# Transformer block with self- and cross-attention and a product-key expert layer

A Trainium2 kernel in raw Bass, and a series of changes to it. Each change is traced through the code, then its result is given.

The kernel runs self- and cross-attention over 8 batches, a layer norm over all 1792 tokens, and then a layer of retrieved experts with 8 heads. In the expert part, TensorE projects queries and matches them with the keys, VectorE picks the best eight per token, and the gather queue fetches expert rows into a ring of slots. VectorE reduces each row against the token, ScalarE applies the activation and builds diagonal matrices, and TensorE sums the weighted rows in PSUM for VectorE to add to `acc`. TensorE, VectorE and ScalarE run the stages of later heads, listed in `PE_STEPS`, `DVE_STEPS` and `ACT_STEPS`, between the tiles of the current head. Counting semaphores order the queues, and drains order dependent VectorE instructions.

## The inputs

The reference program's inputs, by name, type and shape:

~~~text
x: float32 [8, 224, 512]
ctx_1024: float32 [8, 750, 512]
mask_1x1xSxS2_fk0: float32 [1, 1, 224, 750]
L0_attn_qkv_w: float32 [1536, 512]
L0_attn_proj_w: float32 [512, 512]
L0_attn_proj_b: float32 [512]
L0_attn_curvature: float32 [1, 4, 1, 1]
L0_xattn_Wq: float32 [512, 512]
L0_xattn_bq: float32 [512]
L0_xattn_Wk: float32 [512, 512]
L0_xattn_bk: float32 [512]
L0_xattn_Wv: float32 [512, 512]
L0_xattn_bv: float32 [512]
L0_xattn_Wo: float32 [512, 512]
L0_xattn_bo: float32 [512]
L0_ffn_w_q: float32 [512, 2048]
L0_ffn_bn_gamma: float32 [2048]
L0_ffn_bn_beta: float32 [2048]
L0_ffn_keys: float32 [8, 128, 2, 128]
L0_ffn_down_embed: float32 [16384, 512]
L0_ffn_up_embed: float32 [16384, 512]
~~~

## The kernel

This version passes the check below. Parts that the changes do not touch are left out, as marked.

~~~python
from contextlib import ExitStack
import concourse.bass as bass
from concourse import mybir
F32 = mybir.dt.float32
U32 = mybir.dt.uint32
ALU = mybir.AluOpType
ACT = mybir.ActivationFunctionType
AX_X = mybir.AxisListType.X
B, S, D = 8, 224, 512
SC = 750
H, HD = 16, 32
N_SDPA, N_HYP, N_COS = 6, 4, 6
N_DOT = N_SDPA + N_COS
HEADS = (*range(N_SDPA), *range(N_SDPA + N_HYP, H), *range(N_SDPA, N_SDPA + N_HYP))
P = 128
KC = D // P
TT = 112
NT = S // TT
CT, NC = 125, SC // 125
HC = SC // 2
HB = 3 * TT
NU = NT * H
HYW = TT + S
LN_EPS = 1e-5
NEG = -3.0e38
SQRT_HD = float(HD) ** 0.5
def spread(ap, axis, n):
    ap = ap.unsqueeze(axis)
    shape = list(ap.shape)
    shape[axis] = n
    return ap.to_broadcast(shape)
class Steps:
    def __init__(self, sem, per):
        self.sem, self.per = sem, per
    def at(self, b, n):
        return b * self.per + n
def self_units():
    return ([(t, h) for t in range(NT) for h in range(N_DOT)]
            + [(t, h) for t in range(NT) for h in range(N_DOT, H)])
UNITS = self_units()
N_SDOT = NT * N_DOT
V_SELF, V_FROM = 4, 5
ROOT_AT, LN_AT = 8, 13
RECIP_AT = 15
def build_attention(nc, a, x2_dram):
    with ExitStack() as ctx:
        def sb(name, shape, dt=F32):
            return ctx.enter_context(nc.sbuf_tensor(name, shape, dt))
        def psum(name, shape):
            return ctx.enter_context(nc.psum_tensor(name, shape, F32))
        def sem(name):
            return ctx.enter_context(nc.semaphore(name))
        def steps(name, per):
            return Steps(sem(name), per)
# ... lines 55 to 116 left out
        def hyp_part(blocks, t, hh):
            return blocks[:, t:2 * t + 1, hh * TT:(hh + 1) * TT]
        def by_tile(ap):
            return ap.rearrange("p (k n) -> p k n", n=TT)
# ... lines 121 to 183 left out
        def head_rows_of(h):
            return slice(HD * (h % 4), HD * (h % 4 + 1))
        def out_t(t, h):
            return ps_o[t][HD * (h % 4):HD * (h % 4 + 1), (h // 4) * TT:(h // 4 + 1) * TT]
# ... lines 188 to 190 left out
        def batch_of(view, b):
            return view[bass.ds(b, 1)].rearrange("o p t d -> (o p) t d")
        block = ctx.enter_context(nc.Block())
        @block.sync
        def _(sp):
            def weight(dst, src, loaded):
                sp.dma_start(dst[:], src.rearrange("(c p) n -> p c n", p=P)).then_inc(loaded, 16)
            sp.dma_start(x_in[:], batch_of(x_v, 0)).then_inc(x_loaded.sem, 16)
            weight(w_k, a["wk"], w_k_in)
            sp.dma_start(ctx_t[:], batch_of(ctx_v, 0)).then_inc(ctx_loaded.sem, 16)
            weight(w_qkv, a["w_qkv_t"], w_qkv_in)
            for dst, src in ((w_v, "wv"), (w_proj, "w_proj_t"), (w_q, "wq"), (w_o, "wo")):
                weight(dst, a[src], weights_in)
            with sp.Fori(0, B - 1) as b:
                sp.wait_ge(xb_ready.sem, xb_ready.at(b, 1))
                sp.wait_ge(xn_ready.sem, xn_ready.at(b, NT))
                sp.dma_start(x_in[:], batch_of(x_v, b + 1)).then_inc(x_loaded.sem, 16)
                sp.wait_ge(v_done.sem, v_done.at(b, NC))
                sp.dma_start(ctx_t[:], batch_of(ctx_v, b + 1)).then_inc(ctx_loaded.sem, 16)
        @block.tensor
        def _(pe):
            def k_group(b, g, n):
                c, part = g // 2, g % 2
                for kc in range(KC):
                    mm = nc.tensor.matmul(bank[n % 4][:, 0:HC], w_k[:, kc, c * P:(c + 1) * P],
                                          ctx_t[:, kc, part * HC:(part + 1) * HC],
                                          start=(kc == 0), stop=(kc == KC - 1))
                mm.then_inc(k_done.sem, 1)
            def act_transpose(b, t):
                for c in range(KC):
                    mm = nc.tensor.transpose(ps_t[t][:, c * TT:(c + 1) * TT], x_n[:, t, c * P:(c + 1) * P],
                                             ident[0:TT, 0:TT])
                mm.then_inc(act_tr.sem, 1)
            def spread_sums(b, k):
                pe.wait_ge(inv_ready.sem, inv_ready.at(b, k + 1))
                for t in range(NT):
                    for c in range(KC):
                        mm = nc.tensor.matmul(ps_t[t][:, c * TT:(c + 1) * TT], head_rows[:, t * KC + c, :], inv_sum[:],
                                              start=True, stop=True)
                    mm.then_inc(inv_spread_done.sem, 1)
            def project(out, w, t, done):
                for kc in range(KC):
                    mm = nc.tensor.matmul(out[0:TT, :], act_t[:, kc, t * TT:(t + 1) * TT], w[:, kc, :],
                                          start=(kc == 0), stop=(kc == KC - 1))
                mm.then_inc(done.sem, 1)
# ... lines 236 to 248 left out
            with pe.Fori(0, B) as b:
# ... lines 250 to 301 left out
                def scores(u):
# ... lines 303 to 309 left out
                    nc.tensor.matmul(bank[u % 2][0:TT, 0:nk], q_t[rows, h // 4, t * TT:(t + 1) * TT],
                                     keys_t[rows, h // 4, 0:nk], start=True, stop=True).then_inc(s_done.sem, 1)
                def turn(u):
                    t, h = UNITS[u]
                    pe.wait_ge(p_ready.sem, p_ready.at(b, u + 1))
                    if u >= 2:
                        pe.wait_ge(pt_ready.sem, pt_ready.at(b, u - 1))
                    for j in range(t + 1):
                        mm = nc.tensor.transpose(ps_t[u % 2][0:TT, j * TT:(j + 1) * TT],
                                                 prob[:, u % 3, j * TT:(j + 1) * TT], ident[0:TT, 0:TT])
                    mm.then_inc(p_tr.sem, 1)
                def weigh(u):
                    t, h = UNITS[u]
                    pe.wait_ge(pt_ready.sem, pt_ready.at(b, u + 1))
                    for j in range(t + 1):
                        mm = nc.tensor.matmul(out_t(t, h), v_s[:, j, h * HD:(h + 1) * HD],
                                              prob_t[0:TT, u % 2, j * TT:(j + 1) * TT], start=(j == 0), stop=(j == t))
                    mm.then_inc(pv_done.sem, 1)
# ... lines 328 to 405 left out
        def _(dve):
# ... lines 407 to 419 left out
            def norm(b, src, k):
# ... lines 421 to 429 left out
                for t in range(NT):
                    nc.vector.tensor_scalar(x_n[:, t, :], src[:, t, :], mean_var[:, t, 0:1], rstd[:, t:t + 1],
                                            ALU.subtract, ALU.mult).then_inc(xn_ready.sem, 1)
            def act_out(b, k, t):
                dve.wait_ge(act_tr.sem, act_tr.at(b, NT * k + t + 1))
                nc.vector.tensor_copy(act_t[:, :, t * TT:(t + 1) * TT],
                                      ps_t[t][:, 0:KC * TT].rearrange("p (c n) -> p c n", c=KC))\
                    .then_inc(act_ready.sem, 1)
            def v_out(b, j):
                dve.wait_ge(v_done.sem, v_done.at(b, j + 1))
                nc.vector.tensor_tensor(v_c[:, j, :], bank[2 + j % 2][0:CT, :], bv[0:CT, :], ALU.add)\
                    .then_inc(v_ready.sem, 1)
            def inverses(b, k):
                dve.wait_ge(sum_tr.sem, sum_tr.at(b, k + 1))
                nc.vector.reciprocal(inv_sum[:], ps_t[0][0:NU, 0:TT]).then_inc(inv_ready.sem, 1)
            def outputs(b, k):
                for t in range(NT):
                    dve.wait_ge(inv_spread_done.sem, inv_spread_done.at(b, NT * k + t + 1))
                    nc.vector.tensor_copy(inv_spread[:, t, :], ps_t[t][:, 0:KC * TT])
                nc.vector.drain()
                for t in range(NT):
                    nc.vector.tensor_tensor(act_t[:, :, t * TT:(t + 1) * TT],
                                            ps_o[t][:, 0:KC * TT].rearrange("p (c n) -> p c n", c=KC),
                                            inv_spread[:, t, :].rearrange("p (c n) -> p c n", c=KC), ALU.mult)\
                        .then_inc(act_ready.sem, 1)
            with dve.Fori(0, B) as b:
# ... lines 456 to 475 left out
                for r in range(2 * NT):
                    dve.wait_ge(sq_ready.sem, sq_ready.at(b, r + 1))
                    nc.vector.tensor_reduce(sums[:, r, :], squares[:, r % 2, :].rearrange("p (h d) -> p h d", d=HD),
                                            AX_X, ALU.add).then_inc(sq_used.sem, 1)
                nc.vector.drain()
                nc.vector.tensor_tensor(sums[:], sums[:], spread(norm_add[:], 1, 2 * NT), ALU.add)\
# ... lines 482 to 509 left out
                def shift(u):
# ... lines 511 to 520 left out
                    nc.vector.tensor_tensor_reduce(by_tile(neg_s[:, u % 3, 0:nk]), src,
                                                   by_tile(causal[:, off:off + nk]), -1.0, 3.4e38,
                                                   ALU.add, ALU.min, neg_max[:, u:u + 1]).then_inc(s_shifted.sem, 1)
                def turned(u):
                    t, h = UNITS[u]
                    nk = (t + 1) * TT
                    dve.wait_ge(p_tr.sem, p_tr.at(b, u + 1))
                    if u >= 2:
                        dve.wait_ge(pv_done.sem, pv_done.at(b, u - 1))
                    nc.vector.tensor_copy(prob_t[0:TT, u % 2, 0:nk], ps_t[u % 2][0:TT, 0:nk])\
                        .then_inc(pt_ready.sem, 1)
# ... lines 532 to 571 left out
                def masked(u):
                    t = u // H
                    dve.wait_ge(cs_done.sem, cs_done.at(b, u + 1))
                    if u >= 6:
                        dve.wait_ge(cp_tr.sem, cp_tr.at(b, 2 * (u - 6) + 2))
                    nc.vector.scalar_tensor_tensor(ring[:, u % 6, :].rearrange("p (i n) -> p i n", i=2),
                                                   ps_s[u % 2][0:TT, :, 0:HC], 1.0 / SQRT_HD,
                                                   mask[:, t, :].rearrange("p (i n) -> p i n", i=2),
                                                   ALU.mult, ALU.mult).then_inc(cs_masked.sem, 1)
                def shifted(u):
                    t = u // H
                    dve.wait_ge(cs_masked.sem, cs_masked.at(b, u + 1))
                    dve.sem_inc(passed_dve, 1)
                    nc.vector.tensor_tensor_reduce(ring[:, u % 6, :], ring[:, u % 6, :], mask_bias[:, t, :], -1.0, 3.4e38,
                                                   ALU.add, ALU.min, neg_max[:, u:u + 1]).then_inc(cs_shifted.sem, 1)
                for u in range(NU):
                    masked(u)
# ... lines 589 to 609 left out
            def k_out(b, g, n):
                act.wait_ge(k_done.sem, k_done.at(b, g + 1))
                c, part = g // 2, g % 2
                nc.scalar.activation(k_t[:, c, part * HC:(part + 1) * HC], bank[n % 4][:, 0:HC], ACT.Identity,
                                     bias=bk[:, c:c + 1]).then_inc(k_ready.sem, 1)
# ... lines 615 to 660 left out
                def cross_exp(u):
                    act.wait_ge(cs_shifted.sem, cs_shifted.at(b, u + 1))
                    nc.scalar.activation(ring[:, u % 6, :], ring[:, u % 6, :], ACT.Exp, bias=neg_max[:, u:u + 1],
                                         scale=-1.0, accum_out=row_sum[:, u:u + 1]).then_inc(cp_ready.sem, 1)
                def cross_turned(u):
                    for i in range(2):
                        act.wait_ge(cp_tr.sem, cp_tr.at(b, 2 * u + i + 1))
                        if u >= 2 and i == 0:
                            act.wait_ge(cpv_done.sem, cpv_done.at(b, u // 2))
                        nc.scalar.copy(prob_t[0:CT, u % 2, i * HB:(i + 1) * HB], ps_t[i][0:CT, 0:HB])\
                            .then_inc(cpt_ready.sem, 1)
# ... lines 672 to 679 left out
        @block.gpsimd
        def _(pool):
            nc.gpsimd.memset(ident[:], 0.0)
            nc.gpsimd.memset(head_rows[:], 0.0)
            nc.gpsimd.memset(causal[:], 0.0).then_inc(pool_consts, 1)
            pool.wait_ge(pool_consts, 1)
            nc.gpsimd.affine_select(out=ident[:], in_=ident[:], compare_op=ALU.not_equal, fill=1.0, base=0,
                                    pattern=[[-1, P]], channel_multiplier=1).then_inc(pool_consts, 1)
            nc.gpsimd.affine_select(out=head_rows[:].rearrange("r k (g d) -> r k g d", d=HD),
                                    in_=head_rows[:].rearrange("r k (g d) -> r k g d", d=HD),
                                    compare_op=ALU.not_equal, fill=1.0, base=0,
                                    pattern=[[-4, NT * KC], [-1, 4], [0, HD]], channel_multiplier=1)
            nc.gpsimd.affine_select(out=causal[:, 0:TT], in_=causal[:, 0:TT], compare_op=ALU.is_ge, fill=NEG, base=0,
                                    pattern=[[-1, TT]], channel_multiplier=1)
            nc.gpsimd.affine_select(out=causal[:, TT:], in_=causal[:, TT:], compare_op=ALU.is_ge, fill=NEG, base=TT,
                                    pattern=[[-1, S]], channel_multiplier=1).then_inc(pool_consts, 1)
            pool.wait_ge(consts, 2)
            with pool.Fori(0, B) as b:
                def root(k):
                    pool.wait_ge(var_ready.sem, var_ready.at(b, k + 1))
                    nc.gpsimd.tensor_tensor(rstd[:], var_eps[:], minus_half[:], ALU.pow).then_inc(rstd_ready.sem, 1)
                root(0)
                nc.gpsimd.tensor_tensor(x_b[:], x_in[:], spread(proj_b[0:TT, :], 1, NT), ALU.add)\
                    .then_inc(xb_ready.sem, 1)
                for r in range(2 * NT):
                    pool.wait_ge(rot_parts.sem, rot_parts.at(b, r + 1))
                    nc.gpsimd.tensor_tensor(qk[:, r, 0:D], rot_a[:, r % 2, :], rot_b[:, r % 2, :], ALU.add)\
                        .then_inc(rot_ready.sem, 1)
                    pool.wait_ge(rot_ready.sem, rot_ready.at(b, r + 1))
                    if r >= 2:
                        pool.wait_ge(sq_used.sem, sq_used.at(b, r - 1))
                    heads = qk[:, r, N_SDPA * HD:D]
                    nc.gpsimd.tensor_tensor(squares[:, r % 2, :], heads, heads, ALU.mult).then_inc(sq_ready.sem, 1)
                pool.wait_ge(arg_ready.sem, arg_ready.at(b, N_HYP * NT))
                pool.sem_inc(passed_pool, 1)
                nc.gpsimd.tensor_scalar(hyp, arg, 1.0, None, ALU.add).then_inc(arg1_ready.sem, 1)
                pool.wait_ge(hyp_root_ready.sem, hyp_root_ready.at(b, 1))
                nc.gpsimd.tensor_tensor(hyp, hyp, arg, ALU.add).then_inc(hyp_sum_ready.sem, 1)
                pool.wait_ge(hyp_ln_ready.sem, hyp_ln_ready.at(b, 1))
                pool.sem_inc(passed_pool, 1)
                for hh in range(N_HYP):
                    part = hyp[:, :, hh * TT:(hh + 1) * TT]
                    last = nc.gpsimd.tensor_scalar(part, part, root_inv_curv[0:TT, hh:hh + 1], 1e-6, ALU.mult, ALU.add)
                last.then_inc(hyp_scaled.sem, 1)
                root(1)
                nc.gpsimd.tensor_tensor(x_b[:], x1[:], spread(bo[0:TT, :], 1, NT), ALU.add)\
                    .then_inc(x1b_ready.sem, 1)
HF = 8
KD = 128
NK = 128
TOP = 8
NF = 2 * HF
TOK = B * S
NTF = TOK // P
QC = 4
QN = TOK // QC
TPB = 4
NG = -(-NTF // TPB)
RING = 6
HU = 4
SPT = TOP // HU
NV = NTF * SPT
ND = TOP // HU
BN_EPS = 1e-5
PICK = NTF * TOP
def build_norm(nc, x2_dram, acc, xn_all, xn_t, ident):
    with ExitStack() as ctx:
        def sb(name, shape, dt=F32):
            return ctx.enter_context(nc.sbuf_tensor("n_" + name, shape, dt))
        def sem(name):
            return ctx.enter_context(nc.semaphore("n_" + name))
        xn = sb("xn", [P, 2, D])
# ... lines 752 to 756 left out
        ps_t = [ctx.enter_context(nc.psum_tensor(f"n_ps_t{i}", [P, 512], F32)) for i in range(2)]
# ... lines 758 to 767 left out
        @block.sync
        def _(sp):
            for i in range(2):
                n = slice(0, 2) if i == 0 else slice(2, NTF)
                if i == 1:
                    sp.wait_ge(x_loaded, 16)
                sp.dma_start(acc[:, n, :], x2_v[:, n, :]).then_inc(x_loaded, 16)
        @block.gpsimd
        def _(pool):
            nc.gpsimd.memset(minus_half[:], -0.5).then_inc(half_ready, 1)
            pool.sem_inc(copied, 2)
            pool.wait_ge(half_ready, 1)
            with pool.Fori(0, NTF // 2) as i:
                for s in range(2):
                    pool.wait_ge(var_ready, 2 * i + s + 1)
                    nc.gpsimd.tensor_tensor(rstd[:], var_eps[:], minus_half[:], ALU.pow).then_inc(rstd_ready, 1)
                    pool.wait_ge(normed, 2 * i + s + 1)
                    nc.gpsimd.tensor_copy(xn_all[:, bass.ds(2 * i + s, 1), :].rearrange("p o d -> p (o d)"),
                                          xn[:, s, :]).then_inc(copied, 1)
        @block.tensor
        def _(pe):
            pe.sem_inc(turned, 2)
            with pe.Fori(0, NTF // 2) as i:
                for s in range(2):
                    pe.wait_ge(normed, 2 * i + s + 1)
                    pe.wait_ge(turned_out, 2 * i + s + 1)
                    for c in range(KC):
                        mm = nc.tensor.transpose(ps_t[s][:, c * P:(c + 1) * P], xn[:, s, c * P:(c + 1) * P], ident[:])
                    mm.then_inc(turned, 1)
        @block.vector
        def _(dve):
            def tile(n, s, view):
                nc.vector.bn_stats(stats[:], view)
                nc.vector.drain()
                nc.vector.bn_aggr(mean_var[:], stats[:])
                nc.vector.drain()
                nc.vector.tensor_scalar(var_eps[:], mean_var[:, 1:2], LN_EPS, None, ALU.add).then_inc(var_ready, 1)
                dve.wait_ge(copied, n + 1)
                dve.wait_ge(turned, n + 1)
                dve.wait_ge(rstd_ready, n + 1)
                nc.vector.tensor_scalar(xn[:, s, :], view, mean_var[:, 0:1], rstd[:], ALU.subtract, ALU.mult)\
                    .then_inc(normed, 1)
            dve.wait_ge(x_loaded, 16)
            for s in range(2):
                tile(s, s, acc[:, s, :])
            dve.wait_ge(x_loaded, 32)
            with dve.Fori(1, NTF // 2) as i:
                for s in range(2):
                    tile(2 * i + s, s, acc[:, bass.ds(2 * i + s, 1), :].rearrange("p o d -> p (o d)"))
        @block.scalar
        def _(act):
            act.sem_inc(turned_out, 2)
            with act.Fori(0, NTF // 2) as i:
                for s in range(2):
                    act.wait_ge(turned, 2 * i + s + 1 + 2)
                    nc.scalar.copy(xn_t[:, :, bass.ds((2 * i + s) * P, P)],
                                   ps_t[s][:].rearrange("p (c n) -> p c n", c=KC)).then_inc(turned_out, 1)
def build_experts(nc, a, out, acc, xn_all, xn_t, ident):
    with ExitStack() as ctx:
        def sb(name, shape, dt=F32):
            return ctx.enter_context(nc.sbuf_tensor("e_" + name, shape, dt))
        def psum(name, shape):
            return ctx.enter_context(nc.psum_tensor("e_" + name, shape, F32))
        def sem(name):
            return ctx.enter_context(nc.semaphore("e_" + name))
# ... lines 833 to 849 left out
        match = q_t[:].rearrange("p (t k j) -> p t k j", k=TOP, j=TOP)
        top = sb("top", [P, NTF, TOP])
        at = sb("at", [P, NTF, TOP], U32)
        at_xy = sb("at_xy", [P, 2, PICK], U32)
        at_f = sb("at_f", [P, 2, PICK])
        chosen = sb("chosen", [P, 2, PICK])
        eight = sb("eight", [P, TOP])
        soft = sb("soft", [P, NTF, TOP])
        soft_sum = sb("soft_sum", [P, NTF])
        idx_next = sb("idx_next", [P, PICK], U32)
        gate_next = sb("gate_next", [P, PICK])
        idx = sb("idx", [P, PICK], U32)
        gate = sb("gate", [P, PICK])
        hidden = sb("hidden", [P, 2, HU])
        active = sb("active", [P, 2, HU])
        weight = sb("weight", [P, 2, HU])
        diag = sb("diag", [P, TOP, P])
        ps_q = [psum(f"ps_q{i}", [P, 512]) for i in range(QC)]
        ps_m = [psum(f"ps_m{i}", [P, 512]) for i in range(2)]
# ... lines 869 to 878 left out
        searched = sem("searched")
        soft_in = sem("soft_in")
        soft_out = sem("soft_out")
        idx_ready = sem("idx_ready")
        idx_here = sem("idx_here")
        rows_in = [sem(f"rows_in{g}") for g in range(RING)]
        rows_used = sem("rows_used")
        hidden_ready = sem("hidden_ready")
        active_ready = sem("active_ready")
        weight_ready = sem("weight_ready")
        diag_ready = sem("diag_ready")
        acc_done = sem("acc_done")
        out_stored = sem("out_stored")
        passed_dve = sem("passed_dve")
        passed_pool = sem("passed_pool")
        def nth(head, half):
            return 2 * head + half
        def uses(slot):
            return (NV - 1 - slot) // RING + 1
        def first(head):
            return head == 0
        def group(g):
            return range(g * TPB, min(NTF, (g + 1) * TPB))
        PE_STEPS = {**{c: [("project", 0, c)] for c in range(QC)},
                    **{6 + c: [("project", 1, c), ("match", 0, c)] for c in range(QC)},
                    12: [("match", 1, 0), ("match", 1, 1)], 14: [("match", 1, 2), ("match", 1, 3)]}
        DVE_STEPS = {1: [("count", 0, 0)], 2: [("count", 0, 1)], 3: [("count", 0, 2)], 4: [("count", 0, 3)],
                     5: [("affine", 0, 0)],
                     7: [("search", 0, 0), ("count", 1, 0)], 8: [("search", 0, 1), ("count", 1, 1)],
                     9: [("search", 0, 2), ("count", 1, 2)], 10: [("search", 0, 3), ("count", 1, 3)],
                     11: [("affine", 1, 0)],
                     13: [("search", 1, 0), ("search", 1, 1)],
                     15: [("search", 1, 2), ("search", 1, 3), ("pairs", 0, 0)], 16: [("choice", 0, 0)]}
        ACT_STEPS = {4: [("root", 0, 0)], 5: [("affine", 0, 0)], 10: [("root", 1, 0)], 11: [("affine", 1, 0)],
                     15: [("soften", 0, 0)]}
        N_STEPS = 17
        LEAD = 6
        def tile_before(h, t):
            return (h, t - 1) if t >= 1 else (h - 1, NTF - 1)
        def run_heads(steps, unit, finish):
            for k in range(N_STEPS):
                steps(0, k)
            for k in range(LEAD):
                steps(1, k)
            for h in range(HF):
                for t in range(NTF):
                    def step():
                        if h + 1 < HF and t + LEAD < N_STEPS:
                            steps(h + 1, t + LEAD)
                        if h + 2 < HF and t >= NTF - LEAD:
                            steps(h + 2, t - NTF + LEAD)
                    for s in range(SPT):
                        unit(h, t, s, step)
            finish()
        block = ctx.enter_context(nc.Block())
        @block.sync
        def _(sp):
            sp.dma_start(gamma[:], a["gamma"]).then_inc(small_in, 16)
            sp.dma_start(beta[:], a["beta"]).then_inc(small_in, 16)
            w_v = a["ffn_wq"].rearrange("(c p) (f n) -> f p c n", p=P, n=KD)
            k_v = a["keys_t"].rearrange("p (f n) -> f p n", n=NK)
            def block_in(head, half):
                f = head + half * HF
                src = w_v[bass.ds(f, 1)].rearrange("o p c n -> (o p) c n")
                sp.dma_start(w_q[:, half], src).then_inc(w_loaded[half], 16)
                src = k_v[bass.ds(f, 1)].rearrange("o p n -> (o p) n")
                sp.dma_start(keys[:, half], src).then_inc(w_loaded[half], 16)
            for half in range(2):
                block_in(0, half)
            for h in range(HF - 1):
                for half in range(2):
                    sp.wait_ge(sims_made, NG * nth(h, half) + NG)
                    block_in(h + 1, half)
            for t in range(NTF):
                sp.wait_ge(acc_done, NTF * (HF - 1) + t + 1 + 2)
                sp.dma_start(out.rearrange("b s d -> (b s) d")[t * P:(t + 1) * P, :], acc[:, t, :])\
                    .then_inc(out_stored, 16)
            sp.wait_ge(out_stored, 16 * NTF)
        @block.gpsimd
        def _(pool):
            nc.gpsimd.iota(eight[:], [[1, TOP]], channel_multiplier=0, allow_small_or_imprecise_dtypes=True)\
                .then_inc(iota_ready, 1)
            table = a["experts"]
            for h in range(HF):
                pool.wait_ge(idx_ready, h + 1)
                pool.sem_inc(passed_pool, 1)
                for v in range(NV):
                    if v % (NV // 2) == 0:
                        part = slice(v // (NV // 2) * PICK // 2, (v // (NV // 2) + 1) * PICK // 2)
                        nc.gpsimd.tensor_copy(idx[:, part], idx_next[:, part]).then_inc(idx_here, 1)
                        pool.wait_ge(idx_here, 2 * h + v // (NV // 2) + 1)
                    last = v - RING if v >= RING else v + (NV - 1 - v) // RING * RING - NV
                    pool.wait_ge(rows_used, NV * h + last + 1 + RING)
                    pool.sem_inc(passed_pool, 1)
                    for k in range(HU):
                        e = v * HU + k
                        pool.indirect_dma_start(rows[:, v % RING, k, :], None, table[:, :],
                                                bass.IndirectOffsetOnAxis(ap=idx[:, e:e + 1], axis=0))\
                            .then_inc(rows_in[v % RING], 16)
        @block.tensor
        def _(pe):
            def project(head, half, c):
                n = nth(head, half)
                if c == 0:
                    pe.wait_ge(w_loaded[half], 32 * head + 32)
                if not (first(head) and half == 0):
                    pe.wait_ge(q_ready, QC * (n - 1) + c + 1)
                for kc in range(KC):
                    mm = nc.tensor.matmul(ps_q[c][:, 0:QN], w_q[:, half, kc, :], xn_t[:, kc, c * QN:(c + 1) * QN],
                                          start=(kc == 0), stop=(kc == KC - 1))
                mm.then_inc(q_done, 1)
            def match_keys(head, half, g):
                n = nth(head, half)
                pe.wait_ge(q_ready, QC * n + min(g + 2, QC))
                if not (first(head) and half == 0 and g < 2):
                    pe.wait_ge(searched, NG * n + g - 1)
                for i in group(g):
                    mm = nc.tensor.matmul(ps_m[g % 2][:, (i % TPB) * NK:(i % TPB + 1) * NK],
                                          q_t[:, i * P:(i + 1) * P], keys[:, half, :], start=True, stop=True)
                mm.then_inc(sims_made, 1)
            def steps(head, k):
                for stage, half, part in PE_STEPS.get(k, ()):
                    (project if stage == "project" else match_keys)(head, half, part)
            def unit(h, t, s, step):
                v = SPT * t + s
                if s == 0:
                    step()
                    pe.wait_ge(acc_done, NTF * h + t + 1)
                for k in range(HU):
                    pe.wait_ge(diag_ready, HU * (NV * h + v) + k + 1)
                    mm = nc.tensor.matmul(ps_out[t % 2][:], diag[:, HU * (v % ND) + k, :], rows[:, v % RING, k, D:],
                                          start=(s == 0 and k == 0), stop=(s == SPT - 1 and k == HU - 1))
                mm.then_inc(rows_used, 1)
            pe.sem_inc(rows_used, RING)
            run_heads(steps, unit, lambda: None)
        @block.vector
        def _(dve):
            def count(head, half, c):
                dve.wait_ge(q_done, QC * nth(head, half) + c + 1)
                nc.vector.bn_stats(stats[:, c, :], ps_q[c][:, 0:QN])
                if c == QC - 1:
                    nc.vector.drain()
                    nc.vector.bn_aggr(mean_var[:], stats[:].rearrange("p c n -> p (c n)"))
                    nc.vector.drain()
                    nc.vector.tensor_scalar(var_eps[:], mean_var[:, 1:2], BN_EPS, None, ALU.add).then_inc(bn_var, 1)
            def affine(head, half):
                f = head + half * HF
                dve.wait_ge(bn_std, nth(head, half) + 1)
                nc.vector.reciprocal(rstd[:], std[:])
                nc.vector.drain()
                nc.vector.tensor_tensor(scale[:], rstd[:], gamma[:, bass.ds(f, 1)], ALU.mult)
                nc.vector.drain()
                nc.vector.tensor_tensor(shift[:], mean_var[:, 0:1], scale[:], ALU.mult)
                nc.vector.drain()
                nc.vector.tensor_tensor(shift[:], beta[:, bass.ds(f, 1)], shift[:], ALU.subtract)\
                    .then_inc(affine_ready, 1)
            def search(head, half, g):
                dve.wait_ge(sims_made, NG * nth(head, half) + g + 1)
                dve.sem_inc(passed_dve, 1)
                def sims(i):
                    return ps_m[g % 2][:, (i % TPB) * NK:(i % TPB + 1) * NK]
                for i in group(g):
                    nc.vector.max(best[:, half, i, :], sims(i))
                nc.vector.drain()
                for i in group(g):
                    last = nc.vector.max_index(best_at[:, half, i, :], best[:, half, i, :], sims(i))
                last.then_inc(searched, 1)
            def pairs(head):
                nc.vector.drain()
                nc.vector.tensor_tensor(pair, spread(best[:, 0], 3, TOP), spread(best[:, 1], 2, TOP), ALU.add)
                nc.vector.tensor_copy(best_at_f[:], best_at[:])
                nc.vector.drain()
                for t in range(NTF):
                    nc.vector.max(top[:, t, :], pair[:, t].rearrange("p x y -> p (x y)"))
                nc.vector.drain()
                for t in range(NTF):
                    nc.vector.max_index(at[:, t, :], top[:, t, :], pair[:, t].rearrange("p x y -> p (x y)"))
                nc.vector.tensor_tensor(soft[:], top[:], spread(top[:, :, 0], 2, TOP), ALU.subtract)\
                    .then_inc(soft_in, 1)
            def choice(head):
                nc.vector.drain()
                flat = at[:].rearrange("p t k -> p (t k)")
                nc.vector.tensor_scalar(at_xy[:, 0, :], flat, 3, None, ALU.logical_shift_right)
                nc.vector.tensor_scalar(at_xy[:, 1, :], flat, TOP - 1, None, ALU.bitwise_and)
                nc.vector.drain()
                nc.vector.tensor_copy(at_f[:], at_xy[:])
                nc.vector.drain()
                found = match.rearrange("p t k j -> p (t k) j")
                nc.vector.tensor_tensor(found, spread(at_f[:].rearrange("p s n -> p (s n)"), 2, TOP),
                                        spread(eight[:], 1, 2 * PICK), ALU.is_equal)
                nc.vector.drain()
                nc.vector.tensor_tensor(match, match, spread(best_at_f[:].rearrange("p s t j -> p (s t) j"), 2, TOP),
                                        ALU.mult)
                nc.vector.drain()
                nc.vector.tensor_reduce(chosen[:].rearrange("p s n -> p (s n)"), found, AX_X, ALU.add)
                nc.vector.drain()
                dve.wait_ge(soft_out, head + 1)
                nc.vector.tensor_reduce(soft_sum[:], soft[:], AX_X, ALU.add)
                nc.vector.scalar_tensor_tensor(idx_next[:], chosen[:, 0, :], float(NK), chosen[:, 1, :], ALU.mult,
                                               ALU.add).then_inc(idx_ready, 1)
                nc.vector.drain()
                nc.vector.reciprocal(soft_sum[:], soft_sum[:])
                nc.vector.drain()
                nc.vector.tensor_tensor(gate_next[:].rearrange("p (t k) -> p t k", k=TOP), soft[:],
                                        spread(soft_sum[:], 2, TOP), ALU.mult)
            def steps(head, k):
                for stage, half, part in DVE_STEPS.get(k, ()):
                    if stage == "count":
                        count(head, half, part)
                    elif stage == "affine":
                        affine(head, half)
                    elif stage == "search":
                        search(head, half, part)
                    elif stage == "pairs":
                        pairs(head)
                    else:
                        choice(head)
            def add_rows(h, t):
                if h < 0:
                    return
                dve.wait_ge(rows_used, NV * h + SPT * (t + 1) + RING)
                nc.vector.tensor_tensor(acc[:, t, :], acc[:, t, :], ps_out[t % 2][:], ALU.add).then_inc(acc_done, 1)
            def unit(h, t, s, step):
                v = SPT * t + s
                b = v % 2
                dve.wait_ge(rows_in[v % RING], 16 * HU * (uses(v % RING) * h + v // RING + 1))
                for k in range(HU):
                    down = rows[:, v % RING, k, 0:D]
                    last = nc.vector.tensor_tensor_reduce(down, down, xn_all[:, t, :], 1.0, 0.0, ALU.mult, ALU.add,
                                                          hidden[:, b, k:k + 1])
                last.then_inc(hidden_ready, 1)
                if v == 0:
                    nc.vector.drain()
                    nc.vector.tensor_copy(gate[:], gate_next[:])
                    nc.vector.drain()
                if s == 0:
                    step()
                if s == SPT - 1:
                    add_rows(*tile_before(h, t))
                dve.wait_ge(active_ready, NV * h + v + 1)
                nc.vector.tensor_tensor(weight[:, b, :], active[:, b, :], gate[:, HU * v:HU * (v + 1)], ALU.mult)\
                    .then_inc(weight_ready, 1)
            dve.sem_inc(acc_done, 2)
            dve.wait_ge(small_in, 32)
            dve.wait_ge(iota_ready, 1)
            run_heads(steps, unit, lambda: add_rows(HF - 1, NTF - 1))
        @block.scalar
        def _(act):
            def root(head, half):
                act.wait_ge(bn_var, nth(head, half) + 1)
                nc.scalar.activation(std[:], var_eps[:], ACT.Sqrt).then_inc(bn_std, 1)
            def affine(head, half):
                n = nth(head, half)
                act.wait_ge(affine_ready, n + 1)
                if not (first(head) and half == 0):
                    act.wait_ge(sims_made, NG * n)
                for c in range(QC):
                    nc.scalar.activation(q_t[:, c * QN:(c + 1) * QN], ps_q[c][:, 0:QN], ACT.Identity,
                                         bias=shift[:], scale=scale[:]).then_inc(q_ready, 1)
            def soften(head):
                act.wait_ge(soft_in, head + 1)
                nc.scalar.activation(soft[:], soft[:], ACT.Exp).then_inc(soft_out, 1)
            def steps(head, k):
                for stage, half, part in ACT_STEPS.get(k, ()):
                    if stage == "root":
                        root(head, half)
                    elif stage == "affine":
                        affine(head, half)
                    else:
                        soften(head)
            def unit(h, t, s, step):
                v = SPT * t + s
                b = v % 2
                act.wait_ge(hidden_ready, NV * h + v + 1)
                nc.scalar.activation(active[:, b, :], hidden[:, b, :], ACT.Gelu_apprx_tanh).then_inc(active_ready, 1)
                act.wait_ge(weight_ready, NV * h + v + 1)
                act.wait_ge(rows_used, NV * h + v - ND + 1 + RING)
                for k in range(HU):
                    nc.scalar.activation(diag[:, HU * (v % ND) + k, :], ident[:], ACT.Copy, scale=weight[:, b, k:k + 1])\
                        .then_inc(diag_ready, 1)
                if s == 0:
                    step()
            run_heads(steps, unit, lambda: None)
def build(nc, a, out):
    x2_dram = nc.dram_tensor("x2_dram", [TOK, D], F32, kind="Internal").ap()
    build_attention(nc, a, x2_dram)
    with ExitStack() as ctx:
        def sb(name, shape):
            return ctx.enter_context(nc.sbuf_tensor(name, shape, F32))
        acc = sb("acc", [P, NTF, D])
        xn_all = sb("xn_all", [P, NTF, D])
        xn_t = sb("xn_t", [P, KC, TOK])
        ident = sb("ident_f", [P, P])
        with ExitStack() as setup:
            ready = setup.enter_context(nc.semaphore("ident_ready"))
            block = setup.enter_context(nc.Block())
            @block.gpsimd
            def _(pool):
                nc.gpsimd.memset(ident[:], 0.0).then_inc(ready, 1)
                pool.wait_ge(ready, 1)
                nc.gpsimd.affine_select(out=ident[:], in_=ident[:], compare_op=ALU.not_equal, fill=1.0, base=0,
                                        pattern=[[-1, P]], channel_multiplier=1)
        build_norm(nc, x2_dram, acc, xn_all, xn_t, ident)
        build_experts(nc, a, out, acc, xn_all, xn_t, ident)
def kernel(**inputs):
    import numpy as np
    import concourse.bacc as bacc
    from concourse import mybir as mb
    from concourse.bass_utils import run_bass_kernel_spmd as run
    rows = np.concatenate([np.arange(h * HD, (h + 1) * HD) for h in HEADS])
    qkv = inputs["L0_attn_qkv_w"].reshape(3, D, D)[:, rows, :].reshape(3 * D, D)
# ... lines 1190 to 1214 left out
    aps = {k: nc.dram_tensor("in_" + k, v.shape, mb.dt.from_np(v.dtype), kind="ExternalInput").ap() for k, v in arrays.items()}
    out = nc.dram_tensor("out_0", (B, S, D), mb.dt.float32, kind="ExternalOutput").ap()
# ... lines 1217 to 1219 left out
~~~

## The check

Each version is built for the chip and then run in the instruction-level simulator with its race detector on. The run must end, and the outputs must be finite and agree with the reference within bounds. A version can fail by a data race (a PSUM bank conflict among them), a semaphore race, a deadlock, NaN or inf, wrong values, a read of memory that it has not written, or a refusal by the build. The simulator fills memory that was never written with NaN and refuses most reads of bytes that still belong to an earlier tile.

## Change 1, to the kernel above

This one passes the check and is taken as given; a later change starts from it.

~~~diff
--- before.py
+++ after.py
@@ -735,8 +735,8 @@
 QN = TOK // QC
 TPB = 4
 NG = -(-NTF // TPB)
-RING = 6
-HU = 4
+RING = 12
+HU = 2
 SPT = TOP // HU
 NV = NTF * SPT
 ND = TOP // HU
@@ -896,7 +896,7 @@
         def uses(slot):
             return (NV - 1 - slot) // RING + 1
         def first(head):
-            return head == 0
+            return isinstance(head, int) and head == 0
         def group(g):
             return range(g * TPB, min(NTF, (g + 1) * TPB))
         PE_STEPS = {**{c: [("project", 0, c)] for c in range(QC)},
@@ -915,20 +915,28 @@
         LEAD = 6
         def tile_before(h, t):
             return (h, t - 1) if t >= 1 else (h - 1, NTF - 1)
-        def run_heads(steps, unit, finish):
+        def run_heads(steps, unit, finish, eng):
+            def worked(h, t, next_one=True, next_but_one=True):
+                def step():
+                    if next_one and t + LEAD < N_STEPS:
+                        steps(h + 1, t + LEAD)
+                    if next_but_one and t >= NTF - LEAD:
+                        steps(h + 2, t - NTF + LEAD)
+                for s in range(SPT):
+                    unit(h, t, s, step)
             for k in range(N_STEPS):
                 steps(0, k)
             for k in range(LEAD):
                 steps(1, k)
-            for h in range(HF):
-                for t in range(NTF):
-                    def step():
-                        if h + 1 < HF and t + LEAD < N_STEPS:
-                            steps(h + 1, t + LEAD)
-                        if h + 2 < HF and t >= NTF - LEAD:
-                            steps(h + 2, t - NTF + LEAD)
-                    for s in range(SPT):
-                        unit(h, t, s, step)
+            worked(0, 0)
+            with eng.Fori(0, HF - 2) as h:
+                for t in range(1, NTF):
+                    worked(h, t)
+                worked(h + 1, 0)
+            for t in range(1, NTF):
+                worked(HF - 2, t, next_but_one=False)
+            for t in range(NTF):
+                worked(HF - 1, t, next_one=False, next_but_one=False)
             finish()
         block = ctx.enter_context(nc.Block())
         @block.sync
@@ -959,7 +967,7 @@
             nc.gpsimd.iota(eight[:], [[1, TOP]], channel_multiplier=0, allow_small_or_imprecise_dtypes=True)\
                 .then_inc(iota_ready, 1)
             table = a["experts"]
-            for h in range(HF):
+            with pool.Fori(0, HF) as h:
                 pool.wait_ge(idx_ready, h + 1)
                 pool.sem_inc(passed_pool, 1)
                 for v in range(NV):
@@ -1010,7 +1018,7 @@
                                           start=(s == 0 and k == 0), stop=(s == SPT - 1 and k == HU - 1))
                 mm.then_inc(rows_used, 1)
             pe.sem_inc(rows_used, RING)
-            run_heads(steps, unit, lambda: None)
+            run_heads(steps, unit, lambda: None, pe)
         @block.vector
         def _(dve):
             def count(head, half, c):
@@ -1121,7 +1129,7 @@
             dve.sem_inc(acc_done, 2)
             dve.wait_ge(small_in, 32)
             dve.wait_ge(iota_ready, 1)
-            run_heads(steps, unit, lambda: add_rows(HF - 1, NTF - 1))
+            run_heads(steps, unit, lambda: add_rows(HF - 1, NTF - 1), dve)
         @block.scalar
         def _(act):
             def root(head, half):
@@ -1158,7 +1166,7 @@
                         .then_inc(diag_ready, 1)
                 if s == 0:
                     step()
-            run_heads(steps, unit, lambda: None)
+            run_heads(steps, unit, lambda: None, act)
 def build(nc, a, out):
     x2_dram = nc.dram_tensor("x2_dram", [TOK, D], F32, kind="Internal").ap()
     build_attention(nc, a, x2_dram)
~~~

## Change 2, to the kernel above

~~~diff
--- before.py
+++ after.py
@@ -945,7 +945,7 @@
                 sp.dma_start(keys[:, half], src).then_inc(w_loaded[half], 16)
             for half in range(2):
                 block_in(0, half)
-            for h in range(HF - 1):
+            with sp.Fori(0, HF - 1) as h:
                 for half in range(2):
                     sp.wait_ge(sims_made, NG * nth(h, half) + NG)
                     block_in(h + 1, half)
~~~

The change turns the sync queue's unrolled loop over heads, which reloads w_q and keys, into a hardware loop. Two things are to be checked: whether the sims_made wait, computed from the loop value, still holds each reload until the last read of that half of w_q and keys, and whether block_in slices w_v and k_v at the right block when head is a loop value.

Trip h reloads for head h + 1 after `sp.wait_ge(sims_made, NG * nth(h, half) + NG)`, which is 4 * (2h + half) + 4. `sims_made` rises once per `match_keys` call, four calls for each head and half. TensorE issues half 0's projections in steps 0 to 3 and its matches in 6 to 9; half 1's projections come in 6 to 9 and its matches in 12 and 14. The next head's first match is issued after step 14. The Trainium skill's page "TensorE: Matmul & The Clock Gate" states that matmuls complete in program order. The count therefore proves that every read of that half of `w_q` and `keys` is done.

`block_in` computes `f = head + half * HF`. With h from 0 to 6 this gives blocks 1 to 7 and 9 to 15 of the 16 that `NF = 2 * HF` names. `bass.ds(f, 1)` accepts a computed start, so each trip slices its own block. Every reload adds 32 to `w_loaded[half]`, which is what `32 * head + 32` in `project` counts.

Verdict: it passes the check.

Result: the version passed the check.

## Change 3, on top of change 1

~~~diff
--- before.py
+++ after.py
@@ -953,7 +953,7 @@
                 sp.dma_start(keys[:, half], src).then_inc(w_loaded[half], 16)
             for half in range(2):
                 block_in(0, half)
-            for h in range(HF - 1):
+            with sp.Fori(0, HF - 1) as h:
                 for half in range(2):
                     sp.wait_ge(sims_made, NG * nth(h, half) + NG)
                     block_in(h + 1, half)
@@ -1102,7 +1102,7 @@
                     else:
                         choice(head)
             def add_rows(h, t):
-                if h < 0:
+                if isinstance(h, int) and h < 0:
                     return
                 dve.wait_ge(rows_used, NV * h + SPT * (t + 1) + RING)
                 nc.vector.tensor_tensor(acc[:, t, :], acc[:, t, :], ps_out[t % 2][:], ALU.add).then_inc(acc_done, 1)
@@ -1116,7 +1116,6 @@
                                                           hidden[:, b, k:k + 1])
                 last.then_inc(hidden_ready, 1)
                 if v == 0:
-                    nc.vector.drain()
                     nc.vector.tensor_copy(gate[:], gate_next[:])
                     nc.vector.drain()
                 if s == 0:
~~~

The change rolls the sync queue's reload loop, lets add_rows return early only for a negative Python int, and drops the drain ahead of the copy from gate_next to gate. Two things are to be checked: whether gate_next is completely written before that copy reads it for every head, the last included, and whether add_rows issues its addition for every tile when h is a loop value.

`choice` writes `gate_next` for the next head in tile 10 at s = 0. Fifteen units follow, head 7's case included, and each waits on `active_ready`, which answers a `hidden_ready` queued after that write; head 0's write is followed by the drains of head 1's steps 4 and 5. So `gate_next` is complete. In `add_rows` only `worked(0, 0)` brings a Python -1; a loop value is no Python int and reaches the addition.

The copy also overwrites all 112 columns of `gate`. Its last reader is unit 55 of the head before, whose `weight` multiply reads columns 110 and 111. VectorE then waits on `rows_in[0]`, issues two reduces, and issues the copy. That wait reaches back to unit 48, the slot's previous user, and unit 55's `active_ready` wait only to its own reduces. `weight_ready` is awaited by ScalarE alone.

Nothing orders the read before the write, which is a race. The Trainium skill's page "VectorE: DVE Perf Modes" reports one intervening instruction removing the stale reads it measured; two stand here, so only the check's rule is shown broken.

Verdict: it fails with a data race.

Result: the version failed with a data race.

~~~text
RaceCondition: Single-core race (core 0)
WRITE(e_gate) without proper synchronization with prior op READ(e_gate) which is DVE instruction #2804, but this WRITE is only synchronized with DVE instructions through #2802.
Prior Instruction I-6227 : DVE TensorTensor wait:S[e_active_ready]>=R[DVE_tmp_6134] out=[dt.float32@e_weight_set+2:[[4, 128], [1, 2]]] in=[dt.float32@e_active_set+2:[[4, 128], [1, 2]], dt.float32@e_gate_set+110:[[112, 128], [1, 2]]] op=AluOpType.mult  update:S[e_weight_ready]++1
Current Instruction I-6237 : DVE TensorCopy out=[dt.float32@e_gate_set:[[112, 128], [1, 112]]] in=[dt.float32@e_gate_next_set:[[112, 128], [1, 112]]] 
~~~

## Change 4, to the kernel above

~~~diff
--- before.py
+++ after.py
@@ -1111,10 +1111,9 @@
                     nc.vector.drain()
                     nc.vector.tensor_copy(gate[:], gate_next[:])
                     nc.vector.drain()
-                if s == 0:
-                    step()
                 if s == SPT - 1:
                     add_rows(*tile_before(h, t))
+                step()
                 dve.wait_ge(active_ready, NV * h + v + 1)
                 nc.vector.tensor_tensor(weight[:, b, :], active[:, b, :], gate[:, HU * v:HU * (v + 1)], ALU.mult)\
                     .then_inc(weight_ready, 1)
@@ -1156,8 +1155,7 @@
                 for k in range(HU):
                     nc.scalar.activation(diag[:, HU * (v % ND) + k, :], ident[:], ACT.Copy, scale=weight[:, b, k:k + 1])\
                         .then_inc(diag_ready, 1)
-                if s == 0:
-                    step()
+                step()
             run_heads(steps, unit, lambda: None)
 def build(nc, a, out):
     x2_dram = nc.dram_tensor("x2_dram", [TOK, D], F32, kind="Internal").ap()
~~~

The change calls step() in every unit on the vector and scalar engines, no longer only where s is 0, and on the vector engine puts it after add_rows. Two things are to be checked: whether each stage in DVE_STEPS and ACT_STEPS still runs once per head, in pace with PE_STEPS, and whether the new order leaves no cycle of waits through rows_used, acc_done and q_done.

`SPT` is 2, and `step` depends on h and t but not on s. VectorE and ScalarE now run each tile's stages twice, while TensorE still calls `step` under `if s == 0:`. Head 1's step 6 holds no stage of theirs, so the first repeat is step 7, in tile 1.

At s = 0 `search(1, 0, 0)` writes `best` for tiles 0 to 3, drains, and reads it with `max_index`. At s = 1 the same search starts with `max` into `best[:, 0, 0, :]`. No drain lies between. The waits between, `q_done` 13, `active_ready` 3, `rows_in[3]`, `rows_used` 8 and `sims_made` 9, all answer work queued before those reads, and only TensorE waits on `searched`. Read and write are unordered. The rewritten values are the same, so this pair alone would not harm a chip.

The new order closes no circle here: `rows_used` 8 needs units 0 and 1, whose weights are already issued, and `q_done` 13 was met at s = 0. Doubled `searched`, `affine_ready` and `q_ready` counts are a second fault, but this repeated search comes first.

Verdict: it fails with a data race.

Result: the version failed with a data race.

~~~text
RaceCondition: Single-core race (core 0)
WRITE(e_best) without proper synchronization with prior op READ(e_best) which is DVE instruction #2425, but this WRITE is only synchronized with DVE instructions through #2424.
Prior Instruction I-9244 : DVE MaxIndex out=[dt.uint32@e_best_at_set:[[224, 128], [1, 8]]] in=[dt.float32@e_best_set:[[224, 128], [1, 8]], dt.float32@e_ps_m0_set:[[512, 128], [1, 128]]] 
Current Instruction I-9261 : DVE Max out=[dt.float32@e_best_set:[[224, 128], [1, 8]]] in=[dt.float32@e_ps_m0_set:[[512, 128], [1, 128]]] 
~~~
